# A change to a kernel

A Trainium2 kernel in raw Bass. Each change is traced through the code before it is run; then its result is given, and at the end why.

## The inputs

From the reference program:

~~~python
kernel_name = 'mk_sandwich_d1_jaxref_r4_e963f2'
_drawn_inputs = setup_inputs
def setup_inputs(seed: int=0):
    np.random.seed(seed)
    _w = jnp.asarray
    def _L0_attn_setup():
        import jax, jax.numpy as jnp
        import numpy as np
        NUM_HEADS = 32
        HIDDEN = 512
        HEAD_DIM = HIDDEN // NUM_HEADS
        BATCH = 2
        SEQ = 512
        STD = 0.02
        def _split_heads(x):
            b, s, _ = x.shape
            return x.reshape(b, s, NUM_HEADS, HEAD_DIM).transpose(0, 2, 1, 3)
        key = jax.random.key(seed)
        ks = jax.random.split(key, 9)
        def w(k):
            return jax.random.normal(k, (HIDDEN, HIDDEN), dtype=jnp.float32) * STD
        return {'hidden_states': jax.random.normal(ks[0], (BATCH, SEQ, HIDDEN), dtype=jnp.float32), 'Wq': w(ks[1]), 'bq': jnp.zeros((HIDDEN,), jnp.float32), 'Wk': w(ks[2]), 'bk': jnp.zeros((HIDDEN,), jnp.float32), 'Wv': w(ks[3]), 'bv': jnp.zeros((HIDDEN,), jnp.float32), 'Wo': w(ks[4]), 'bo': jnp.zeros((HIDDEN,), jnp.float32)}
    _L0_attn_in = _L0_attn_setup()
    def _L0_ffn_setup():
        import jax, jax.numpy as jnp
        import numpy as np
        B, S, H, I = (1, 64, 512, 1536)
        def _quantized_matmul(x, w, scale):
            wq = w.astype(jnp.float8_e4m3fn).astype(x.dtype)
            y = jnp.einsum('bsi,io->bso', x, wq)
            return y * scale
        key = jax.random.key(seed)
        ks = jax.random.split(key, 7)
        return {'x': jax.random.normal(ks[0], (B, S, H), dtype=jnp.float32), 'gate_w': jax.random.normal(ks[1], (H, I), dtype=jnp.float32) * 0.02, 'up_w': jax.random.normal(ks[2], (H, I), dtype=jnp.float32) * 0.02, 'down_w': jax.random.normal(ks[3], (I, H), dtype=jnp.float32) * 0.02, 'gate_scale': jax.random.uniform(ks[4], (I,), dtype=jnp.float32, minval=0.5, maxval=1.5), 'up_scale': jax.random.uniform(ks[5], (I,), dtype=jnp.float32, minval=0.5, maxval=1.5), 'down_scale': jax.random.uniform(ks[6], (H,), dtype=jnp.float32, minval=0.5, maxval=1.5)}
    _L0_ffn_in = _L0_ffn_setup()
    _d = {'L0_attn_hidden_states': _L0_attn_in['hidden_states'], 'L0_attn_Wq': _L0_attn_in['Wq'], 'L0_attn_bq': _L0_attn_in['bq'], 'L0_attn_Wk': _L0_attn_in['Wk'], 'L0_attn_bk': _L0_attn_in['bk'], 'L0_attn_Wv': _L0_attn_in['Wv'], 'L0_attn_bv': _L0_attn_in['bv'], 'L0_attn_Wo': _L0_attn_in['Wo'], 'L0_attn_bo': _L0_attn_in['bo'], 'L0_ffn_gate_w': _L0_ffn_in['gate_w'], 'L0_ffn_up_w': _L0_ffn_in['up_w'], 'L0_ffn_down_w': _L0_ffn_in['down_w'], 'L0_ffn_gate_scale': _L0_ffn_in['gate_scale'], 'L0_ffn_up_scale': _L0_ffn_in['up_scale'], 'L0_ffn_down_scale': _L0_ffn_in['down_scale']}
    _x0 = _d['L0_attn_hidden_states']
    _d['L0_attn_hidden_states'] = jax.random.normal(jax.random.fold_in(jax.random.key(seed), 1), (8, 512, 512), dtype=_x0.dtype)
    del _x0
    return _d
def setup_inputs(seed=0):
    import zlib
    import numpy as np
    out = dict(_drawn_inputs(seed))
    spreads = {'L0_attn_bq': (0.0, 0.8),
     'L0_attn_bk': (0.0, 0.8),
     'L0_attn_bv': (0.0, 0.1),
     'L0_attn_bo': (0.0, 0.1)}
    factors = {'L0_attn_Wq': 2.875, 'L0_attn_Wk': 2.825}
    for name, (base, spread) in spreads.items():
        noise = np.random.default_rng([zlib.crc32(name.encode()), seed]).standard_normal(out[name].shape)
        drawn = base * np.exp(spread * noise) if base else spread * noise
        out[name] = jnp.asarray(drawn.astype(out[name].dtype))
    for name, factor in factors.items():
        out[name] = (out[name] * factor).astype(out[name].dtype)
    return out
~~~

## The kernel

This version passes the check below. Parts that the changes do not touch are left out, as marked.

~~~python
from contextlib import ExitStack
import concourse.bass as bass
from concourse import mybir
F32 = mybir.dt.float32
F32R = mybir.dt.float32r
F16 = mybir.dt.float16
BF16 = mybir.dt.bfloat16
I32 = mybir.dt.int32
ALU = mybir.AluOpType
ACT = mybir.ActivationFunctionType
AX = mybir.AxisListType
P = 128
NH = 32
D = 16
GH = 4
EPS = 1e-5
SETS = 4
LEAD = 28
RING = 3
UNIT = 4096.0
IDENT, SUMS, STACKS_CLEAR, ONES, CONSTS = 2, 5, 7, 8, 8
# ... lines 22 to 29 left out
def sums(dve, n, T, width, stats, mean, spread, varpe, stat_done, step_done, half=0.5):
# ... lines 31 to 34 left out
def spreads(dve, n, T, width, stats, mean, spread, varpe, stat_done, step_done, half=0.5):
# ... lines 36 to 42 left out
def layer(nc, x, Wq, bq, Wk, bk, Wv, bv, Wo, bo, gate_w, up_w, down_w, gate_s, up_s, down_s, out):
    with ExitStack() as ctx:
        B, S, H = x.shape
        middle = nc.dram_tensor("middle_rows", [B + 1, S, H], F32, kind="Internal").ap()
        ident = ctx.enter_context(nc.sbuf_tensor("ident", [P, P], F32))
# ... lines 48 to 53 left out
def ffn_tiles(nc, ctx, B, S, H, I):
    T = S // P
    KC = H // P
    F = I // P
    sb = lambda name, shape, dt=F32: ctx.enter_context(nc.sbuf_tensor(name, shape, dt))
    ps = lambda name, shape: ctx.enter_context(nc.psum_tensor(name, shape, F32))
    sem = lambda name: ctx.enter_context(nc.semaphore(name))
# ... lines 61 to 75 left out
    f.xT_l = sb("xT_low_ffn", [P, 2, KC, S], F16)
# ... lines 77 to 84 left out
    f.w_in = {n: sem(f"{n}_weights_in") for n in ("gate", "up", "down")}
# ... lines 86 to 95 left out
def attention_pass(nc, ctx, block, ident, x, Wq, bq, Wk, bk, Wv, bv, Wo, bo, ffn_weights, ffn_scales, middle):
    B, S, H = x.shape
    T = S // P
    KC = H // P
    G = NH // GH
    O = G // 2
    STEPS = G * T
    turns = ExitStack()
    sb = lambda name, shape, dt=F32: turns.enter_context(nc.sbuf_tensor(name, shape, dt))
    keep = lambda name, shape, dt=F32: ctx.enter_context(nc.sbuf_tensor(name, shape, dt, side="right"))
    ps = lambda name, shape: turns.enter_context(nc.psum_tensor(name, shape, F32))
    sem = lambda name: ctx.enter_context(nc.semaphore(name))
# ... lines 108 to 113 stand in the diff
    x_rows = sb("x_rows", [P, T, H])
    x_res = keep("x_residual", [P, 2, H])
    y = keep("y", [P, T, H])
    xT_h = sb("xT_high", [P, KC, S], F32R)
# ... lines 118 to 124 stand in the diff
    zeros = sb("zeros", [32, 2, S], F16)
    ones = sb("ones", [P, P], F32R)
    v_one = sb("v_around_ones", [P, 2, T, NH // 2, 3, D])
    q_st = sb("q_stack", [P, SETS * 2, S], F16)
    k_st = sb("k_stack", [P, SETS * 2, S], F16)
    probs = sb("probs", [P, 2, GH, S])
    cT_h = keep("ctxT_high", [P, O, S], F32R)
    cT_l = keep("ctxT_low", [P, O, S], F32R)
    ctx_raw = keep("ctx_raw", [P, 2, S])
    ctx_odd = keep("ctx_odd_groups", [P, S])
    den = keep("denominators", [P, 2, S])
    rec = keep("reciprocals", [P, S])
    two = keep("two", [P, 1])
    maxima = sb("maxima", [P, 2, GH * T])
    max_part = sb("max_parts", [GH * T, 2, PARTS, P], F16)
    norms = {n: {k: keep(f"{k}_{n}", s) for k, s in (("stats", [P, T, 6]), ("mean", [P, T]), ("spread", [P, 3, T]),
                                                   ("varpe", [P, T]), ("rstd", [P, T]), ("offset", [P, T]))} for n in ("in", "out")}
    rot = [ps(f"maxima_scores{i}", [P, S]) for i in range(RING)]
    work = [ps(f"scores{i}", [P, S]) for i in range(RING)]
    cps = ps("contexts", [P, S])
    side = ps("side", [P, S])
    w_in = {n: sem(f"w{n}_in") for n in "qkvo"}
    b_in = sem("biases_in")
    w_split = sem("w_split")
    w_high = sem("w_high")
# ... lines 150 to 163 stand in the diff
    res_in = [sem(f"x_residual_in{i}") for i in range(2)]
    ln_stat = {n: sem(f"ln_{n}_stat") for n in ("in", "out")}
    ln_step = {n: sem(f"ln_{n}_step") for n in ("in", "out")}
# ... lines 167 to 170 left out
    side_free = sem("side_free")
# ... lines 172 to 175 left out
    qk_h = sem("qk_high_ready")
    qk_high = sem("qk_high_rounded")
    qk_l = sem("qk_low_ready")
    stack_in = [sem(f"stack_in{i}") for i in range(SETS)]
# ... lines 180 to 195 left out
    c_norm = sem("ctx_normalised")
    c_l = sem("ctx_low_ready")
    yn_ready = sem("y_normalised")
# ... lines 199 to 204 stand in the diff
        g, k = divmod(i, GH * T)
        return "s", g, k // (2 * T) * 2 + 1 - k % 2, k // 2 % T
    def rot_start(lo, hi):
        for i in range(lo, hi):
# ... lines 209 to 211 left out
    def rot_step(b, n):
        lo = LEAD + n * T
        out = [(maximum(i % MAXIMA), b + i // MAXIMA) for i in range(lo, lo + T) if b + i // MAXIMA < B]
        if lo % (GH * T) == 0:
            later, g = divmod(lo // (GH * T) - 1, G)
# ... lines 217 to 224 left out
    rot_at = {e: p for p, e in enumerate(rot_order)}
    def probs_free(s):
        return PROBS0 + s - RING + 1
    ahead = [("q", 0), ("k", 0), ("q", 1), ("k", 1), ("v", 0), ("v", 1), ("v", 2)]
# ... lines 229 to 236 left out
    NEXT = 17
    side_ends = {n: (what, i) for n, (what, i, _, last) in side_steps.items() if last == KC}
    in_turn = [i for n, i in sorted(side_ends.items()) if n < NEXT and n]
    before_turn = [i for n, i in sorted(side_ends.items()) if n >= NEXT] + [side_ends[0]]
    side_order = [(i, 0) for i in ahead + [side_ends[0]]] + [(i, 0) for i in in_turn if i[0] != "o"]
    side_order += [(i, n) for n in range(1, B) for i in before_turn + in_turn]
# ... lines 243 to 250 stand in the diff
        if b == 0 and n == 0:
            lo = 0
        return (what, i, lo, hi, later) if ((what, i), later) in side_at else (None, 0, 0, 0, 0)
    def side_end(b, n):
        item = side_ends.get(n)
# ... lines 256 to 266 stand in the diff
        for g in (2 * i - 2, 2 * i - 1):
            if g >= 0:
                engine.wait_ge(stack_in[g % SETS], filled(n, g))
            elif n > 0:
                engine.wait_ge(stack_in[g % SETS], filled(n - 1, g + G))
    def slots(g):
        s = g % SETS
        return slice(s * 2, s * 2 + 2)
# ... lines 275 to 277 left out
    I = gate_w.shape[1]
    gate_d = nc.dram_tensor("gate_rounded", [H, I], F16, kind="Internal").ap()
    up_d = nc.dram_tensor("up_rounded", [H, I], F16, kind="Internal").ap()
    down_d = nc.dram_tensor("down_rounded", [I, H], F16, kind="Internal").ap()
    w_raws, w_magic = (shift[:], factor[:, 1, :].bitcast(F32)), shift_bits[:].bitcast(F32)
    w_out = factor[:, 0, 0:H // 2].bitcast(F16)
    jobs = [(w[c * P:c * P + P, q * H:q * H + H], d[c * P:c * P + P, q * H:q * H + H])
# ... lines 285 to 301 left out
    DOWN_PARTS = 4
    shared = Shared()
    shared.ffn, shared.minus_half, shared.XS = ffn, minus_half, XS
    shared.side_free, shared.side_items = side_free, SIDES + T
# ... lines 306 to 308 left out
    def _(sp):
        def load_weight(n, W, slot):
            dst = probs[:, slot]
            if n == "o":
                v = W.rearrange("(o e j d) n -> j e d o n", o=O, e=2, j=GH)
                for j in range(GH):
                    for e in range(2):
                        lo = 32 * j + D * e
                        sp.dma_start(dst[lo:lo + D, :, :], v[j, e]).then_inc(w_in[n], 16)
            else:
                sp.dma_start(dst, W.rearrange("(c p) n -> p c n", p=P)).then_inc(w_in[n], 16)
# ... lines 320 to 355 stand in the diff
                sp.dma_start(q_st[3 + 4 * r:P:64, slots(g), :], max_part[:, g % 2, r, :]).then_inc(m_in[g % 2], 16)
        def send_rows(n, t):
            sp.wait_ge(r_ready, (n - 1) * T + t + 1)
# ... lines 359 to 363 left out
        def denominators_even(k):
# ... lines 365 to 368 left out
            for j in range(GH):
                lo = 2 * D * j
                sp.dma_start(den[lo:lo + D, slot, :], ctx_raw[lo + D:lo + 2 * D, slot, :]).then_inc(den_even, 16)
        def contexts_together(k):
            slot = k % O % 2
            sp.wait_ge(c1_out, k + 1)
            for j in range(GH):
                lo = 2 * D * j
                sp.dma_start(den[lo + D:lo + 2 * D, slot, :], ctx_odd[lo:lo + D, :]).then_inc(den_odd, 16)
            sp.wait_ge(den_even, (k + 1) * GH * 16)
# ... lines 379 to 389 stand in the diff
        load_raw(1)
        sp.wait_ge(rot_full, rot_at[("x", T - 1), 0] + 1)
        load_x(1)
        max_rows(0, 0)
        def turn(b, last):
            for n in range(STEPS):
                if n % T == 0:
                    later, g = divmod(n // T + SETS - 1, G)
                    if b + later < B:
                        if b * STEPS + n:
                            sp.wait_ge(st_full, GH * (b * STEPS + n))
# ... lines 401 to 421 stand in the diff
                if j is not None:
                    sp.wait_ge(quant, j + 1)
                    sp.dma_start(jobs[j][1], w_out).then_inc(quant_out, 16)
                    if j + 2 < len(jobs):
                        load_raw(j + 2)
                if n == 14 and last:
                    sp.wait_ge(side_free, side_at[("k", KC - 1), b] + 1)
                    sp.wait_ge(rot_free, rot_at[("x", T - 1), b] + 1)
# ... lines 430 to 435 stand in the diff
                    sp.dma_start(ffn.ds_rows[:], down_s.partition_broadcast(P)).then_inc(ffn.s_in, 16)
                if last and 15 <= n < 15 + 2 * KC:
                    name, c = ("gate", "up")[(n - 15) // KC], (n - 15) % KC
                    rows, dst = ((gate_d, ffn.gate_q), (up_d, ffn.up_q))[(n - 15) // KC]
                    sp.dma_start(dst[:, c, :], rows[c * P:c * P + P, :]).then_inc(ffn.w_in[name], 16)
                if last and 23 <= n < 23 + DOWN_PARTS:
                    part = ffn.F // DOWN_PARTS
                    blocks = slice((n - 23) * part, (n - 23) * part + part)
                    sp.dma_start(ffn.down_in[:, blocks, :], down_d.rearrange("(f p) h -> p f h", p=P)[:, blocks, :]).then_inc(ffn.w_in["down"], 16)
# ... lines 445 to 450 left out
        contexts_together(B * O - 1)
# ... lines 452 to 461 left out
    def _(pool):
        def inverse_std(name, n):
# ... lines 464 to 467 left out
            pool.tensor_tensor(a["offset"][:], a["mean"][:], a["rstd"][:], ALU.mult).then_inc(ln_offset[name], 1)
        pool.memset(ident[:], 0.0).then_inc(const_a, 1)
        pool.wait_ge(const_a, 1)
# ... lines 471 to 474 left out
        pool.memset(ones[:].bitcast(F32), 1.0).then_inc(const_a, 1)
        pool.memset(q_st[:], -UNIT).then_inc(const_a, 1)
        pool.memset(zeros[:], 0.0).then_inc(const_a, 1)
        pool.memset(v_one[:], 1.0).then_inc(const_a, 1)
        pool.wait_ge(const_a, 3)
        inverse_std("in", 0)
        def times_reciprocal(k, o):
            pool.wait_ge(den_rec, k + 1)
            pool.tensor_tensor(den[:, o % 2, :], den[:, o % 2, :], rec[:], ALU.mult).then_inc(den_one, 1)
        def normalise(k, o, last_use):
# ... lines 485 to 488 left out
            pool.tensor_tensor(den[:, o % 2, :], den[:, o % 2, :], rec[:], ALU.mult).then_inc(den_fine, 1)
            pool.wait_ge(den_fine, k + 1)
            pool.tensor_tensor(cT_h[:, o, :], ctx_raw[:, o % 2, :], den[:, o % 2, :], ALU.mult).then_inc(c_h, 1)
            pool.wait_ge(c_h, k + 1)
            pool.tensor_tensor(ctx_raw[:, o % 2, :], ctx_raw[:, o % 2, :], den[:, o % 2, :], ALU.mult).then_inc(c_norm, 1)
            pool.wait_ge(c_norm, k + 1)
            pool.tensor_tensor(cT_l[:, o, :], ctx_raw[:, o % 2, :], cT_h[:, o, :].bitcast(F32), ALU.subtract).then_inc(c_l, 1)
        def weight_sum(j):
            pool.wait_ge(magic, j + 1)
            w_raw = w_raws[j % 2]
            pool.tensor_tensor(w_raw, w_raw, w_magic, ALU.add).then_inc(summed, 1)
            pool.wait_ge(summed, j + 1)
            pool.tensor_tensor(w_raw, w_raw, w_magic, ALU.subtract).then_inc(rounded, 1)
        def weight_round(j):
            pool.wait_ge(big, j + 1)
            pool.tensor_tensor(w_magic, w_magic, w_magic, ALU.subtract).then_inc(not_number, 1)
            pool.wait_ge(not_number, j + 1)
            if j:
                pool.wait_ge(quant_out, j * 16)
            pool.tensor_tensor(w_out, w_raws[j % 2], w_magic, ALU.add).then_inc(quant, 1)
        def add_residual(n, t):
# ... lines 510 to 527 stand in the diff
            refilled(pool, n, item[1])
# ... lines 529 to 534 stand in the diff
                if before and before[0][0] in "qk":
                    parts(before[1], before[0])
                if n == 2 and b:
# ... lines 538 to 540 left out
                if n == 5 and not last:
# ... lines 542 to 544 left out
                if n == 16:
                    normalise(b * O, 0, side_at[("o", T - 1), b] + 1 if b else None)
# ... lines 547 to 549 left out
                    times_reciprocal(b * O + 1, 1)
                if n == 21:
                    normalise(b * O + 1, 1, None)
# ... lines 553 to 564 stand in the diff
                    weight_sum(j)
                j = job_at(ROUND_AT, b, n)
                if j is not None:
                    weight_round(j)
                if last and n == 27:
# ... lines 570 to 578 left out
    @block.scalar
    def _(act):
        act.sem_inc(p_full, PROBS0)
# ... lines 582 to 598 stand in the diff
        def side_high(n, item, at):
            what, i = item
            if what not in "qk":
                return
# ... lines 603 to 615 stand in the diff
            act.copy(xT_h[:, :, t * P:t * P + P], rot[p % RING][:].rearrange("p (c t) -> p c t", c=KC)).then_inc(xTh, 1)
        def normalise(name, rows, done, n, t):
            act.wait_ge(ln_offset[name], n + 1)
            act.activation(rows[:, t, :], rows[:, t, :], ACT.Identity, bias=norms[name]["offset"][:, t:t + 1],
                           scale=norms[name]["rstd"][:, t:t + 1]).then_inc(done, 1)
        def contexts_even(b, o):
# ... lines 622 to 624 left out
            act.copy(ctx_raw[:, o % 2, :], cps[:]).then_inc(c0_out, 1)
        def contexts_odd(k):
# ... lines 627 to 630 left out
            act.copy(ctx_odd[:], cps[:]).then_inc(c1_out, 1)
# ... lines 632 to 637 left out
        def invert_back(k):
            act.wait_ge(den_ln, k + 1)
            act.activation(rec[:], rec[:], ACT.Exp, scale=-1.0).then_inc(den_rec, 1)
# ... lines 641 to 657 stand in the diff
        side_high(0, ("q", 1), side_at[("q", 1), 0])
        side_high(0, ("k", 1), side_at[("k", 1), 0])
        weight_high("o")
        act.wait_ge(const_a, CONSTS)
        def turn(b, last):
            for n in range(STEPS):
                g, c = divmod(n, T)
                before = side_end(b, n - 1)
                if XT0 <= n < XT0 + T and not last:
# ... lines 667 to 674 stand in the diff
                    act.activation(probs[:, n % 2, j, :], work[(b * (GH * STEPS) + GH * n + j) % RING][:], ACT.Exp, scale=float(D) ** -0.5).then_inc(p_full, 1)
                    if j == 1 and inverted >= 0:
                        invert(inverted, inverted % O)
                    if j == 1 and refined >= 0:
                        refine(refined, refined % O)
                    if j == 3 and inverted >= 0:
                        invert_back(inverted)
# ... lines 682 to 685 left out
                if n in (6, 7, 8, 9) and not last:
# ... lines 687 to 706 left out
    def _(dve):
        dve.wait_ge(const_a, 2)
# ... lines 709 to 711 left out
        def weight_low(n):
            i = "qkvo".index(n)
            for c in range(KC):
                dve.wait_ge(w_high, i * KC + c + 1)
                src, high, dst = probs[:, i % 2, c, :], w_h[n][:, c, :].bitcast(F32), w_l[n][:, c, :]
                if n in "qk":
                    src = src.rearrange("p (a u e d) -> p a e d u", u=2, e=2, d=D)
                    high, dst = (a.rearrange("p (a e d u) -> p a e d u", u=2, e=2, d=D) for a in (high, dst))
                last = dve.tensor_tensor(dst, src, high, ALU.subtract)
            last.then_inc(w_split, 1)
        def stats(name, rows, t):
            dve.bn_stats(norms[name]["stats"][:, t, :], rows[:, t, :]).then_inc(ln_stat[name], 1)
        def moments(name, n, parts=(sums, spreads)):
            a = norms[name]
            for part in parts:
                part(dve, n, T, H, a["stats"], a["mean"], a["spread"], a["varpe"], ln_stat[name], ln_step[name], -0.5)
        def normalise(name, rows, done, n, t):
            if t == 0:
                dve.wait_ge(ln_rstd[name], n + 1)
            dve.tensor_scalar(rows[:, t, :], rows[:, t, :], norms[name]["mean"][:, t:t + 1],
                              norms[name]["rstd"][:, t:t + 1], ALU.add, ALU.mult).then_inc(done, 1)
        def take(n, item):
            what, i = item
            at = side_at[item, n]
            bank = START_BANKS[at % 3] if n == 0 and item in ahead else side
            if what == "v":
                dve.wait_ge(side_full, at + 1)
                for e in range(2):
                    dst = v_one[:, n % 2, i, :, 2 * e, :].rearrange("p (a j) d -> p a j d", j=GH)
                    src, bias = (a.rearrange("p (a e j d) -> p e a j d", e=2, j=GH, d=D)[:, e] for a in (bank[:], bv_rows[:]))
# ... lines 742 to 753 stand in the diff
                dve.wait_ge(rows_out, (n - 1) * T * 16)
            dve.tensor_tensor(y[:, t, :], (ffn.acc[:, t, :] if n == B else side[:]), bo_rows[:], ALU.add).then_inc(side_free, 1)
        def reduce_maxima(n, item):
            p = rot_at[item, n]
            bank = rot[p % RING]
            if item[0] == "s":
                _, g, j, qc = item
                at = j % 2 * 2 * T + j // 2 * T + qc
                dve.wait_ge(rot_full, p + 1)
                dve.tensor_reduce(maxima[:, g % 2, at:at + 1], bank[:], AX.X, ALU.max).then_inc(rot_free, 1)
            elif item[0] == "x":
                toks = slice(item[1] * P, item[1] * P + P)
                dve.wait_ge(xTh, n * T + item[1] + 1)
                dve.tensor_tensor(xT_l[:, :, toks], bank[:].rearrange("p (c t) -> p c t", c=KC),
                                  xT_h[:, :, toks].bitcast(F32), ALU.subtract).then_inc(rot_free, 1)
            elif item[0] == "f":
                toks = slice(item[1] * P, item[1] * P + P)
                dve.wait_ge(ffn.xTh, item[1] + 1)
                dve.scalar_tensor_tensor(ffn.xT_l[:, 0, :, toks], bank[:].rearrange("p (c t) -> p c t", c=KC), XS,
                                         ffn.xT_h[:, 0, :, toks], ALU.mult, ALU.subtract).then_inc(rot_free, 1)
            else:
                g = item[1]
                rows = bank[0:GH * T, 0:P]
                dve.wait_ge(rot_full, p + 1)
                dve.wait_ge(m_in[g % 2], MAX0 + (n * (G // 2) + g // 2) * MAXROWS)
                dve.tensor_scalar(max_part[:, g % 2, 0, :], rows, 1.0 / UNIT, None, ALU.mult).then_inc(max_step, 1)
                dve.wait_ge(max_step, n * G + g + 1)
# ... lines 781 to 799 stand in the diff
        moments("in", 0)
        for t in range(T):
            normalise("in", x_rows, xn_ready, 0, t)
# ... lines 803 to 820 stand in the diff
        take(0, ("v", 1))
        reductions(10, 16)
        take(0, ("v", 2))
        reductions(16, LEAD)
        dve.wait_ge(const_a, CONSTS)
        def first_rows():
# ... lines 827 to 830 left out
            aggregate(dve, 0, T, H, a["stats"], a["mean"], a["spread"], a["varpe"], ffn.ln_stat["in"], ffn.ln_step["in"])
            dve.wait_ge(ffn.s_in, 48)
            dve.tensor_scalar(ffn.gs[:], ffn.gs_in[:], 1.0 / XS, None, ALU.mult).then_inc(ffn.s_ready, 1)
            dve.tensor_scalar(ffn.us[:], ffn.us_in[:], 1.0 / XS, None, ALU.mult).then_inc(ffn.s_ready, 1)
        def turn(b, last):
            for n in range(STEPS):
# ... lines 837 to 840 left out
                if last and n == 27:
                    dve.wait_ge(ffn.ln_rstd["in"], 1)
                    for t in range(T):
                        dve.tensor_scalar(ffn.x_rows[:, t, :], ffn.x_rows[:, t, :], ffn.norms["in"]["mean"][:, t:t + 1],
                                          ffn.norms["in"]["rstd"][:, t:t + 1], ALU.subtract, ALU.mult).then_inc(ffn.xn_ready, 1)
                k = -1
                for item, of in items:
# ... lines 848 to 853 left out
                    if k == 1 and before and before[0][0] == "o":
                        dve.wait_ge(side_free, side_at[before] + 1)
# ... lines 856 to 865 left out
                if last and n >= STEPS - DOWN_PARTS:
                    part, i = ffn.F // DOWN_PARTS, n - STEPS + DOWN_PARTS
# ... lines 868 to 893 left out
    def _(pe):
        pe.sem_inc(pv_done, PV0)
        pe.wait_ge(const_a, IDENT)
        def product(out, left, right, first, last):
            for i, (a, c) in enumerate(((0, 0), (1, 0), (0, 1))):
                mm = pe.matmul(out, left[a], right[c], start=first and i == 0, stop=last and i == 2)
            return mm
        def side_piece(at, n, item, c):
            what, i = item
            starts = n == 0 and item in ahead
            bank = START_BANKS[at % 3] if starts else side
# ... lines 905 to 910 left out
            if what in "qk":
                mm = product(bank[:], (w_h[what][:, c, toks], w_l[what][:, c, toks]),
                             (xT_h[:, c, :], xT_l[:, c, :]), c == 0, c == KC - 1)
            elif what == "v":
                mm = product(bank[:], (xT_h[:, c, toks], xT_l[:, c, toks]),
                             (w_h["v"][:, c, :], w_l["v"][:, c, :]), c == 0, c == KC - 1)
            else:
                if c == 0:
                    pe.wait_ge(c_l, n * O)
                mm = product(ffn.acc[:, i, :] if n == B else side[:], (cT_h[:, c, toks], cT_l[:, c, toks]),
# ... lines 921 to 923 left out
        def rot_item(n, item):
            p = rot_at[item, n]
            bank = rot[p % RING]
            if p >= RING:
                pe.wait_ge(rot_free, p - RING + 1)
            if item[0] == "s":
                _, g, j, qc = item
                if j == 1 and qc == 0:
                    pe.wait_ge(stack_in[g % SETS], filled(n, g))
                s = (g % SETS) * 2 + j // 2
                half = slice(64 * (j % 2), 64 * (j % 2) + 64)
                mm = pe.matmul(bank[:], q_st[half, s, qc * P:qc * P + P], k_st[half, s, :], start=True, stop=True)
            elif item[0] in "xf":
                rows = x_rows if item[0] == "x" else ffn.x_rows
                if item[0] == "x":
                    pe.wait_ge(xn_ready, n * T + item[1] + 1)
                else:
                    pe.wait_ge(ffn.xn_ready, item[1] + 1)
                for c in range(KC):
                    mm = pe.transpose(bank[:, c * P:c * P + P], rows[:, item[1], c * P:c * P + P], ident[:])
            else:
                g = item[1]
                pe.wait_ge(rot_free, rot_at[maximum((g + 1) * GH * T - 1), n] + 1)
                mm = pe.transpose(bank[0:GH * T, 0:P], maxima[:, g % 2, :], ident[:])
            mm.then_inc(rot_full, 1)
        def score(b, n, j):
# ... lines 950 to 954 left out
            s = (g % SETS) * 2 + j // 2
            half = slice(64 * (j % 2), 64 * (j % 2) + 64)
            mm = pe.matmul(work[i % RING][:], k_st[half, s, c * P:c * P + P], q_st[half, s, :], start=True, stop=True)
            mm.then_inc(st_full, 1)
        def contexts(b, n):
            g, c = divmod(n, T)
            pe.wait_ge(p_full, PROBS0 + (b * STEPS + n + 1) * GH)
            if g == 0:
                pe.wait_ge(side_free, side_at[("v", c), b] + 1)
# ... lines 964 to 968 left out
            for j in range(GH):
                pair = slice(g % 2, g % 2 + 2)
# ... lines 971 to 981 stand in the diff
            for c in range(KC):
                side_piece(side_at[(what, i), 0], 0, (what, i), c)
        def maxima_products(lo, hi):
# ... lines 985 to 998 stand in the diff
        maxima_products(0, 5)
        whole("v", 0)
# ... lines 1001 to 1005 left out
        pe.wait_ge(side_free, side_at[("v", 1), 0] + 1)
        pe.wait_ge(o_low, KC)
        pe.wait_ge(const_a, CONSTS)
        def turn(b, last):
            for n in range(STEPS):
                items = rot_step(b, n)
                what, i, lo, hi, later = side_step(b, n)
                if items and items[0][0][0] == "x":
                    rot_item(items[0][1], items[0][0])
# ... lines 1015 to 1039 left out
def ffn_pass(nc, ctx, block, shared, ident, middle, out):
    B, S, H = out.shape
    T = S // P
    KC = H // P
    XS = shared.XS
    f = shared.ffn
    F = f.F
    gate_q, up_q, down_q, gs, us, ds_rows = f.gate_q, f.up_q, f.down_q, f.gs, f.us, f.ds_rows
    x_rows, x_res, y, xT_h, xT_l, gate, fuse, fuse_h, fuse_l = f.x_rows, f.x_res, f.y, f.xT_h, f.xT_l, f.gate, f.fuse, f.fuse_h, f.fuse_l
    norms, ring, acc = f.norms, f.ring, f.acc
    f_down_ready = f.down_ready
    w_in, s_ready, x_in, ln_stat, ln_step, ln_rstd, xn_ready, xTh = f.w_in, f.s_ready, f.x_in, f.ln_stat, f.ln_step, f.ln_rstd, f.xn_ready, f.xTh
    TURN = F - 2
    sem = lambda name: ctx.enter_context(nc.semaphore(name))
# ... lines 1054 to 1202 left out
    def _(pe):
        def transposes(n, half):
# ... lines 1205 to 1207 left out
            for c in (2 * half, 2 * half + 1):
                for t in range(T):
                    mm = pe.transpose(ring[:, half, c % 2, t * P:t * P + P], x_rows[:, t, c * P:c * P + P], ident[:])
                mm.then_inc(xT_full, 1)
        def gate_up(b, f, first):
# ... lines 1213 to 1223 left out
            for w, weight in enumerate((gate_q, up_q)):
                for c in range(KC):
                    for i, part in enumerate((xT_h, xT_l)):
                        mm = pe.matmul(ring[:, f % 2, w, :], weight[:, c, f * P:f * P + P], part[:, b % 2, c, :],
                                       start=(c == 0 and i == 0), stop=(c == KC - 1 and i == 1))
                mm.then_inc(gu_full, 1)
        def down(b, f, first):
# ... lines 1231 to 1236 left out
            for t in range(T):
                toks = slice(t * P, t * P + P)
                for i, part in enumerate((fuse_h, fuse_l)):
                    mm = pe.matmul(acc[:, t, :], part[:, f % 2, toks], down_q[:, f, :],
# ... lines 1241 to 1276 left out
~~~

## The check

Each version is built for the chip and then run in the instruction-level simulator with its race detector on. The run must end, and the outputs must be finite and agree with the reference within bounds. A version can fail by a data race, a semaphore race, a deadlock, NaN or inf, wrong values, a read of memory that it has not written, or a refusal by the build. The simulator fills memory that was never written with NaN and refuses most reads of bytes that still belong to an earlier tile. The race detector takes semaphore waits and drains, with what follows from them, as order. Queue order serves between TensorE's matmuls and transposes, except in the row-tile case below; on another engine it does not order a compute instruction's write after an earlier compute instruction's read, whatever the distance. It also counts as data races, when nothing orders them, two engines on one PSUM bank and 32-partition quadrant, reads included; two matmuls from different row tiles of one tiling mode into one bank and quadrant; and two Pool instructions in which different Q7 cores both read or both write the same 16 partitions, the cores being counted from each operand's start partition. A wait on an engine's compute instruction covers its earlier compute instructions. Most reads of SBUF or PSUM bytes last written under another tensor's name are refused, padding included.

## Change 1, to the kernel above

~~~diff
--- before.py
+++ after.py
@@ -108,6 +108,11 @@
     w_h = {n: (keep if n == "o" else sb)(f"w{n}_high", [P, KC, H], F32R) for n in "qkvo"}
     w_l = {n: (keep if n == "o" else sb)(f"w{n}_low", [P, KC, H], F32R) for n in "qkvo"}
     b_qk = keep("bias_qk", [P, 2, O])
+    b_raw = keep("bias_qk_unscaled", [P, 2, O])
+    sizes = keep("channel_squares", [P, 2, O])
+    s_shift = keep("channel_shift_small", [P, O])
+    s_steps = keep("channel_shift_steps", [P, O], I32)
+    s_qk = keep("channel_factors_qk", [P, 2, O], I32)
     bv_rows = sb("bias_v_rows", [P, H])
     bo_rows = keep("bias_o_rows", [P, H])
     minus_half = keep("minus_half", [P, T])
@@ -118,7 +123,6 @@
     xT_l = sb("xT_low", [P, KC, S], F32R)
     qkT = sb("qkT", [P, 4, S], F16)
     qk_sum = sb("qk_sum", [P, S])
-    b_row, b_turned = y[0:1, 0:2, :], y[0:1, 2:4, :]
     shift = sb("channel_shift", [P, H])
     shift_bits = sb("channel_shift_bits", [P, H], I32)
     factor = sb("channel_factors", [P, 2, H], I32)
@@ -150,14 +154,9 @@
     b_rows_in = sem("bias_qk_rows_in")
     squared = sem("squares_ready")
     sizes_full = sem("channel_squares_summed")
-    b_squared = sem("bias_squares_ready")
-    q_size_out = sem("channel_squares_q_copied")
     k_clear = sem("k_stack_cleared")
     o_low = sem("wo_low_ready")
     factor_step = sem("channel_factor_step")
-    b_scaled = sem("bias_rows_scaled")
-    q_scaled = sem("wq_scaled")
-    k_scaled = sem("wk_scaled")
     units_in = sem("stack_units_in")
     const_a = sem("constants_made")
     x_in = sem("x_in")
@@ -199,6 +198,7 @@
     r_ready = sem("row_sum_ready")
     rows_out = sem("rows_out")
     PROBS0, PV0, MAX0 = 3, 2, 16
+    FACTORS = 7
     MAXIMA = NH * T
     XT0 = 13
     def maximum(i):
@@ -243,8 +243,6 @@
     side_at = {e: p for p, e in enumerate(side_order)}
     SIDES = len(side_order)
     START_BANKS = (side, cps, work[2])
-    b_square = xT_l[0:1, 0:2, :]
-    q_size = ctx_raw[:, 0, :]
     def side_step(b, n):
         what, i, lo, hi = side_steps.get(n, (None, 0, 0, 0))
         later = b + of_next(n)
@@ -256,11 +254,8 @@
         return (item, b + of_next(n)) if item and (item, b + of_next(n)) in side_at else None
     def of_next(n):
         return 1 if n >= NEXT else 0
-    FIRST_QK = 4
-    def in_turn(n, item):
-        return n > 0 or item not in ahead
     def qk_number(n, item):
-        return (n * O + item[1]) * 2 + "qk".index(item[0]) - FIRST_QK
+        return (n * O + item[1]) * 2 + "qk".index(item[0])
     def filled(n, g):
         return (n * (G // SETS) + g // SETS + 1) * FILL
     def refilled(engine, n, i):
@@ -320,36 +315,39 @@
         def load_x(n):
             sp.dma_start(x_rows[:], x[n % B].rearrange("(t p) h -> p t h", p=P)).then_inc(x_in, 16)
         load_x(0)
-        for i, bias in enumerate((bq, bk)):
-            sp.dma_start(b_row[:, i, :], bias.rearrange("(a n) -> a n", a=1)).then_inc(b_rows_in, 16)
         load_weight("q", Wq, 0)
         load_weight("k", Wk, 1)
+        for i, bias in enumerate((bq, bk)):
+            turned = bias.rearrange("(o g u w) -> g u w o", g=2, u=2, w=2 * D)
+            for g in range(2):
+                for u in range(2):
+                    lo = 64 * g
+                    sp.dma_start(b_raw[lo + u:lo + 64:2, i, :], turned[g, u], allow_slow_non_contiguous=True).then_inc(b_rows_in, 16)
         sp.dma_start(bv_rows[:], bv.partition_broadcast(P)).then_inc(b_in, 16)
         sp.dma_start(bo_rows[:], bo.partition_broadcast(P)).then_inc(b_in, 16)
         sp.wait_ge(const_a, STACKS_CLEAR)
         sp.wait_ge(k_clear, 1)
         for r in range(PARTS):
             sp.dma_start(k_st[3 + 4 * r:P:64, :, :], q_st[2 * r:2 * r + 2, :, :]).then_inc(units_in, 16)
-        sp.wait_ge(b_scaled, 2 * O)
-        for i in range(2):
-            sp.dma_start(b_qk[:, i, :], b_turned[:, i, :], allow_slow_non_contiguous=True).then_inc(b_in, 16)
         sp.wait_ge(w_split, 1)
         load_weight("v", Wv, 0)
         sp.wait_ge(units_in, PARTS * 16)
-        def parts_made(n, item):
-            if in_turn(n, item):
-                sp.wait_ge(qk_l, qk_number(n, item) + 1)
-            else:
-                sp.wait_ge(side_free, side_at[item, n] + 1)
-        def fill(n, g):
+        def fill_zeros(g):
+            sp.dma_start(q_st[3:P:4, slots(g), :], zeros[:]).then_inc(stack_in[g % SETS], 16)
+        def fill_q(n, g):
             half = slice(64 * (g % 2), 64 * (g % 2) + 64)
-            sp.dma_start(q_st[3:P:4, slots(g), :], zeros[:]).then_inc(stack_in[g % SETS], 16)
-            parts_made(n, ("q", g // 2))
+            sp.wait_ge(qk_l, qk_number(n, ("q", g // 2)) + 1)
             for r, (part, _) in enumerate(PRODUCTS):
                 sp.dma_start(q_st[r:P:4, slots(g), :], qkT[half, part, :]).then_inc(stack_in[g % SETS], 16)
-            parts_made(n, ("k", g // 2))
+        def fill_k(n, g):
+            half = slice(64 * (g % 2), 64 * (g % 2) + 64)
+            sp.wait_ge(qk_l, qk_number(n, ("k", g // 2)) + 1)
             for r, (_, part) in enumerate(PRODUCTS):
                 sp.dma_start(k_st[r:P:4, slots(g), :], qkT[half, 2 + part, :]).then_inc(stack_in[g % SETS], 16)
+        def fill(n, g):
+            fill_zeros(g)
+            fill_q(n, g)
+            fill_k(n, g)
         def max_rows(n, g):
             sp.wait_ge(rot_free, rot_at[("t", g), n] + 1)
             for r in range(PARTS):
@@ -379,11 +377,16 @@
             for j in range(GH):
                 lo = 2 * D * j
                 sp.dma_start(ctx_raw[lo + D:lo + 2 * D, slot, :], ctx_odd[lo + D:lo + 2 * D, :]).then_inc(ctx_in, 16)
-        fill(0, 0)
-        fill(0, 1)
+        for g in range(3):
+            fill_zeros(g)
+        for g in range(2):
+            fill_q(0, g)
+        for g in range(2):
+            fill_k(0, g)
         sp.wait_ge(w_split, 2)
         load_weight("o", Wo, 1)
-        fill(0, 2)
+        fill_q(0, 2)
+        fill_k(0, 2)
         def load_raw(j):
             sp.dma_start(w_raws[j % 2], jobs[j][0]).then_inc(raw_in[j % 2], 16)
         load_raw(0)
@@ -401,21 +404,23 @@
                         fill(b + later, g)
                 if n % 8 == 5:
                     denominators_even(b * O + n // 8)
-                if n % 8 == 1 and b * O + n // 8:
+                if n % 8 == 1 and b * O + n // 8 and not (last and n > 1):
                     contexts_together(b * O + n // 8 - 1)
                 if n % T == 1:
                     later, g = divmod(n // T + 1, G)
                     if b + later < B:
                         max_rows(b + later, g)
+                if n % 8 == 1 and last and n > 1:
+                    contexts_together(b * O + n // 8 - 1)
                 if n == 6 and b:
                     load_residual(b, 0)
                     load_residual(b, 1)
-                if n == 23 and b:
+                if n == (26 if last else 23) and b:
                     load_residual(b, 2)
                     load_residual(b, 3)
                     send_rows(b, 0)
                     send_rows(b, 1)
-                if n == 27 and b:
+                if n == (30 if last else 27) and b:
                     send_rows(b, 2)
                     send_rows(b, 3)
                 j = job_at(STORE_AT, b, n)
@@ -430,6 +435,7 @@
                     sp.wait_ge(rows_out, T * 16)
                     sp.dma_start(ffn.x_rows[:], middle[1].rearrange("(t p) h -> p t h", p=P)).then_inc(ffn.x_in, 16)
                     sp.wait_ge(quant_out, len(jobs) * 16)
+                if n == 18 and last:
                     gate_s, up_s, down_s = ffn_scales
                     sp.dma_start(ffn.gs_in[:], gate_s.rearrange("(f p) -> p f", p=P), allow_slow_non_contiguous=True).then_inc(ffn.s_in, 16)
                     sp.dma_start(ffn.us_in[:], up_s.rearrange("(f p) -> p f", p=P), allow_slow_non_contiguous=True).then_inc(ffn.s_in, 16)
@@ -510,18 +516,6 @@
             pool.wait_ge(yn_ready, (n - 1) * T + t + 1)
             pool.wait_ge(res_in[t % 2], ((n - 1) * 2 + t // 2 + 1) * 16)
             pool.tensor_tensor(y[:, t, :], y[:, t, :], x_res[:, t % 2, :], ALU.add).then_inc(r_ready, 1)
-        pool.wait_ge(factor_step, 4)
-        pool.wait_ge(b_rows_in, 32)
-        for i in range(2):
-            for o in range(O):
-                row, by = (a.rearrange("p (g u e d) -> p g e d u", g=2, u=2, e=2)
-                           for a in (b_row[0:1, i, o * P:o * P + P], factor[0:1, i, o * P:o * P + P].bitcast(F32)))
-                dst = b_turned[:, i, :].rearrange("p (g e d u o) -> p o g e d u", g=2, e=2, u=2, o=O)[:, o]
-                pool.tensor_tensor(dst, row, by, ALU.mult).then_inc(b_scaled, 1)
-        for c in range(KC):
-            pool.wait_ge(w_high, 3 * KC + c + 1)
-            pool.tensor_tensor(w_l["o"][:, c, :], probs[:, 1, c, :], w_h["o"][:, c, :].bitcast(F32), ALU.subtract).then_inc(o_low, 1)
-        pool.wait_ge(const_a, CONSTS)
         def parts(n, item):
             number, part = qk_number(n, item), 2 * "qk".index(item[0])
             pool.wait_ge(side_free, side_at[item, n] + 1)
@@ -529,6 +523,12 @@
             pool.tensor_copy(qkT[:, part, :], qk_sum[:]).then_inc(qk_high, 1)
             pool.wait_ge(qk_high, number + 1)
             pool.tensor_tensor(qkT[:, part + 1, :], qk_sum[:], qkT[:, part, :], ALU.subtract).then_inc(qk_l, 1)
+        for item in ahead[:4]:
+            parts(0, item)
+        for c in range(KC):
+            pool.wait_ge(w_high, 3 * KC + c + 1)
+            pool.tensor_tensor(w_l["o"][:, c, :], probs[:, 1, c, :], w_h["o"][:, c, :].bitcast(F32), ALU.subtract).then_inc(o_low, 1)
+        pool.wait_ge(const_a, CONSTS)
         def turn(b, last):
             for n in range(STEPS):
                 before = side_end(b, n - 1)
@@ -553,12 +553,12 @@
                 if n == 22 and b:
                     add_residual(b, 0)
                     add_residual(b, 1)
-                if n == 25 and b:
+                if n == (27 if last else 25) and b:
                     add_residual(b, 2)
                     add_residual(b, 3)
-                if n == 26:
+                if n == (28 if last else 26):
                     times_reciprocal(b * O + 2, 2)
-                if n == (28 if last else 27):
+                if n == (29 if last else 27):
                     normalise(b * O + 2, 2, None)
                 j = job_at(SUM_AT, b, n)
                 if j is not None:
@@ -582,17 +582,16 @@
         act.preload_act_table_set("natural_log_exp_and_others")
         def squares(n):
             i = "qk".index(n)
-            act.wait_ge(w_in[n], 16)
             for c in range(KC):
-                act.activation((cT_h, cT_l)[i][:, c, :], probs[:, i, c, :], ACT.Square).then_inc(squared, 1)
+                src = probs[:, i, c, :].rearrange("p (a u e d) -> p a e d u", u=2, e=2, d=D)
+                dst = (cT_h, cT_l)[i][:, c, :].rearrange("p (a e d u) -> p a e d u", u=2, e=2, d=D)
+                act.activation(dst, src, ACT.Square).then_inc(squared, 1)
         def weight_high(n):
             i = "qkvo".index(n)
-            if n in "vo":
-                act.wait_ge(w_in[n], 128 if n == "o" else 16)
+            act.wait_ge(w_in[n], 128 if n == "o" else 16)
             for c in range(KC):
                 src, dst = probs[:, i % 2, c, :], w_h[n][:, c, :]
                 if n in "qk":
-                    act.wait_ge((q_scaled, k_scaled)[i], c + 1)
                     src = src.rearrange("p (a u e d) -> p a e d u", u=2, e=2, d=D)
                     dst = dst.rearrange("p (a e d u) -> p a e d u", u=2, e=2, d=D)
                 act.copy(dst, src).then_inc(w_high, 1)
@@ -603,13 +602,10 @@
             bank = START_BANKS[at % 3] if n == 0 and item in ahead else side
             act.wait_ge(side_full, at + 1)
             part = 2 * "qk".index(what)
-            if in_turn(n, item):
-                if qk_number(n, item) > 0:
-                    act.wait_ge(qk_l, qk_number(n, item))
-                act.activation(qk_sum[:], bank[:], ACT.Identity, bias=b_qk[:, part // 2, i:i + 1]).then_inc(side_free, 1)
-                return
-            refilled(act, n, i)
-            act.activation(qkT[:, part, :], bank[:], ACT.Identity, bias=b_qk[:, part // 2, i:i + 1]).then_inc(qk_h, 1)
+            if qk_number(n, item) > 0:
+                act.wait_ge(qk_l, qk_number(n, item))
+            act.activation(qk_sum[:], bank[:], ACT.Identity, bias=b_qk[:, part // 2, i:i + 1],
+                           scale=s_qk[:, part // 2, i:i + 1].bitcast(F32)).then_inc(side_free, 1)
         def turned_high(n, t):
             p = rot_at[("x", t), n]
             act.wait_ge(rot_full, p + 1)
@@ -641,17 +637,13 @@
         def refine(k, o):
             act.wait_ge(den_one, k + 1)
             act.activation(den[:, o % 2, :], den[:, o % 2, :], ACT.Identity, bias=two[:], scale=-1.0).then_inc(den_two, 1)
-        act.wait_ge(b_rows_in, 32)
-        act.activation(b_square, b_row[:], ACT.Square, scale=(H + 3.0) ** -0.5).then_inc(b_squared, 1)
-        squares("q")
-        act.wait_ge(sizes_full, 1)
-        act.copy(q_size, work[0][:]).then_inc(q_size_out, 1)
-        squares("k")
+        weight_high("q")
+        weight_high("k")
         for t in range(T):
             turned_high(0, t)
-        weight_high("q")
-        weight_high("k")
-        act.wait_ge(b_in, 64)
+        squares("q")
+        squares("k")
+        act.wait_ge(factor_step, FACTORS)
         side_high(0, ("q", 0), side_at[("q", 0), 0])
         side_high(0, ("k", 0), side_at[("k", 0), 0])
         weight_high("v")
@@ -667,8 +659,8 @@
                     turned_high(b + 1, n - XT0)
                 if before:
                     side_high(before[1], before[0], side_at[before])
-                inverted = {2: b * O - 1, 10: b * O, 20: b * O + 1, 26: b * O + 2}.get(n, -1)
-                refined = {3: b * O - 1, 11: b * O, 21: b * O + 1, 28 if last else 27: b * O + 2}.get(n, -1)
+                inverted = {2: b * O - 1, 10: b * O, 20: b * O + 1, 28 if last else 26: b * O + 2}.get(n, -1)
+                refined = {3: b * O - 1, 11: b * O, 21: b * O + 1, 29 if last else 27: b * O + 2}.get(n, -1)
                 act.wait_ge(pv_done, PV0 + b * STEPS + n - 1)
                 for j in range(GH):
                     act.wait_ge(st_full, b * (GH * STEPS) + GH * n + j + 1)
@@ -742,12 +734,6 @@
                     dve.tensor_tensor(dst, src, bias, ALU.add).then_inc((v_half, side_free)[e], 1)
             elif what == "o":
                 take_out(at, n, i)
-            else:
-                k = (n * O + i) * 2 + "qk".index(what)
-                part = 2 * "qk".index(what)
-                dve.wait_ge(qk_h, k + 1)
-                dve.scalar_tensor_tensor(qkT[:, part + 1, :], bank[:], b_qk[:, part // 2, i:i + 1], qkT[:, part, :],
-                                         ALU.add, ALU.subtract).then_inc(side_free, 1)
         def take_out(at, n, t):
             dve.wait_ge(side_full, at + 1)
             if n > 1:
@@ -781,19 +767,21 @@
                 dve.scalar_tensor_tensor(max_part[:, g % 2, 1, :], rows, 1.0 / UNIT, max_part[:, g % 2, 0, :],
                                          ALU.mult, ALU.subtract).then_inc(rot_free, 1)
         def channel_factors():
-            dve.wait_ge(q_size_out, 1)
-            dve.wait_ge(sizes_full, 2)
-            dve.tensor_tensor(shift[:], work[1][:].bitcast(I32), q_size.bitcast(I32), ALU.subtract).then_inc(factor_step, 1)
+            dve.wait_ge(b_rows_in, 8 * 16)
+            dve.scalar_tensor_tensor(sizes[:], b_raw[:], 1.0 / (H + 3.0), b_raw[:], ALU.mult, ALU.mult).then_inc(factor_step, 1)
+            dve.wait_ge(sizes_full, 1)
             dve.wait_ge(factor_step, 1)
-            dve.tensor_scalar(shift_bits[:], shift[:], 2.0 ** -25, None, ALU.mult).then_inc(factor_step, 1)
+            sums_in = work[0][:, 0:4 * O].rearrange("p (i o w) -> p i o w", i=2, w=2)[:, :, :, 0]
+            dve.tensor_tensor(sizes[:], sums_in, sizes[:], ALU.add).then_inc(factor_step, 1)
             dve.wait_ge(factor_step, 2)
+            dve.tensor_tensor(s_shift[:], sizes[:, 1, :].bitcast(I32), sizes[:, 0, :].bitcast(I32), ALU.subtract).then_inc(factor_step, 1)
+            dve.wait_ge(factor_step, 3)
+            dve.tensor_scalar(s_steps[:], s_shift[:], 2.0 ** -25, None, ALU.mult).then_inc(factor_step, 1)
+            dve.wait_ge(factor_step, 4)
             for i, sign in enumerate((1.0, -1.0)):
-                dve.tensor_scalar(factor[:, i, :], shift_bits[:], sign * 2.0 ** 23, 127.0 * 2.0 ** 23, ALU.mult, ALU.add).then_inc(factor_step, 1)
-            dve.wait_ge(factor_step, 3)
-            dve.wait_ge(factor_step, 4)
-            for i, done in enumerate((q_scaled, k_scaled)):
-                for c in range(KC):
-                    dve.tensor_tensor(probs[:, i, c, :], probs[:, i, c, :], factor[:, i, :].bitcast(F32), ALU.mult).then_inc(done, 1)
+                dve.tensor_scalar(s_qk[:, i, :], s_steps[:], sign * 2.0 ** 23, 127.0 * 2.0 ** 23, ALU.mult, ALU.add).then_inc(factor_step, 1)
+            dve.wait_ge(factor_step, 6)
+            dve.tensor_tensor(b_qk[:], b_raw[:], s_qk[:].bitcast(F32), ALU.mult).then_inc(factor_step, 1)
         dve.wait_ge(x_in, 16)
         for t in range(T):
             stats("in", x_rows, t)
@@ -803,18 +791,14 @@
         def reductions(lo, hi):
             for part, n in rot_start(lo, hi):
                 reduce_maxima(n, part)
-        channel_factors()
+        weight_low("q")
         for t in range(T):
             reduce_maxima(0, ("x", t))
-        weight_low("q")
         weight_low("k")
-        take(0, ("q", 0))
-        take(0, ("k", 0))
+        channel_factors()
         weight_low("v")
         reductions(0, 5)
-        take(0, ("q", 1))
-        take(0, ("k", 1))
-        dve.wait_ge(b_in, 64)
+        dve.wait_ge(b_in, 32)
         dve.wait_ge(const_a, ONES)
         take(0, ("v", 0))
         reductions(5, 10)
@@ -971,11 +955,15 @@
                 mm = pe.matmul(cps[32 * j:32 * j + 32, :], v_one[:, b % 2, c, g // 2 * GH + j, pair, :].rearrange("p e d -> p (e d)"),
                                probs[:, n % 2, j, :], start=(c == 0), stop=(c == T - 1))
             mm.then_inc(pv_done, 1)
-        def channel_sums(i):
-            for c in range(KC):
-                pe.wait_ge(squared, i * KC + c + 1)
-                pe.matmul(work[i][:], ones[:], (cT_h, cT_l)[i][:, c, :], start=(c == 0), stop=False)
-            pe.matmul(work[i][:], ones[0:1, :], b_square[:, i, :], start=False, stop=True).then_inc(sizes_full, 1)
+        def channel_sums():
+            for i in range(2):
+                pe.wait_ge(squared, (i + 1) * KC)
+                for o in range(O):
+                    at = 2 * (i * O + o)
+                    for c in range(KC):
+                        mm = pe.matmul(work[0][:, at:at + 2], (cT_h, cT_l)[i][:, c, o * P:o * P + P], ones[:, 0:2],
+                                       start=(c == 0), stop=(c == KC - 1))
+            mm.then_inc(sizes_full, 1)
         def whole(what, i):
             if i == 0:
                 pe.wait_ge(w_split, "qkv".index(what) + 1)
@@ -985,14 +973,10 @@
             for part, n in rot_start(lo, hi):
                 rot_item(n, part)
         pe.wait_ge(const_a, SUMS)
-        pe.wait_ge(b_squared, 1)
-        channel_sums(0)
-        rot_item(0, ("x", 0))
-        rot_item(0, ("x", 1))
-        channel_sums(1)
-        rot_item(0, ("x", 2))
-        rot_item(0, ("x", 3))
+        for t in range(T):
+            rot_item(0, ("x", t))
         whole("q", 0)
+        channel_sums()
         whole("k", 0)
         whole("q", 1)
         whole("k", 1)
~~~

### Trace

1. The hunks in order.
 - Allocations: `b_raw`, `sizes`, `s_shift`, `s_steps`, `s_qk` are added with `keep`; the views `b_row`, `b_turned` go.
 - Semaphores: `b_squared`, `q_size_out`, `b_scaled`, `q_scaled`, `k_scaled` go; `FACTORS = 7` is added; `b_square`, `q_size`, `in_turn`, `FIRST_QK` go, so `qk_number` starts at 0.
 - SP: bias loads become 8 strided DMAs into `b_raw`; `fill` is split into three parts; the start order is zeros 0..2, q 0..1, k 0..1, weight o, q 2, k 2. In the turn, `contexts_together`, residual loads, row sends and FFN scale loads move on the last turn.
 - Pool: the bias scaling goes; `parts` runs for `ahead[:4]` before `o_low`; last-turn residual and reciprocal steps shift.
 - Act: squares read raw weights, permuted; `weight_high` drops scaling; `side_high` always writes `qk_sum` with scale `s_qk`; start order changes.
 - DVE: `take` loses its q/k branch; `channel_factors` works on [P, 2, O]; order changes.
 - PE: `channel_sums` makes N=2 matmuls into `work[0]`; start order changes.

2. Growth in space. `b_raw`, `sizes`, `s_qk` have 2·O = 8 elements, 32 bytes; `s_shift` and `s_steps` 16 bytes. With O = 4 that is 128 bytes per partition, before padding. The total cannot be formed from printed lines. Growth is small.

3. Bias layout. `bias.rearrange("(o g u w) -> g u w o", g=2, u=2, w=2 * D)` has 512 = 4·2·2·32, so w = 32. The destination `b_raw[lo + u:lo + 64:2, i, :]` with lo = 64g gives 32 partitions for u = 0 (lo..lo+62) and 32 for u = 1 (lo+1..lo+63). Partition is 64g + 2w + u, with w = 16e + d. The weight permutation `(a u e d) -> a e d u` places column a·64 + e·32 + d·2 + u, and a = 2o + g. So column o·128 + 64g + 2(16e+d) + u matches the bias partition. Four (g, u) choices over two biases give 8 DMAs, 128 in all, and the wait is `8 * 16`. All 128 partitions are covered. Do two DMAs overlap bytes? The u strides interleave without overlap. The destination steps partitions in dim 0 only.

4. Squares. `src = probs[:, i, c, :].rearrange("p (a u e d) -> p a e d u")`; destination permuted the same. Each has p plus four free dims: does that exceed the operand form? `weight_high` builds the same views, `src.rearrange("p (a u e d) -> p a e d u")`, but its destination as well is five dims, and e,d merge: e stride 16, d stride 1 gives one dim of 32, so (a, ed, u) is three dims. On the destination, e stride 32 and d stride 2 merge alike. The form is therefore at most three free dims after merging, and the same view pair is used by `act.copy(dst, src)`. The output is F32R for PE. It closes.

 Does `squares` need a wait for `w_in`? Act ran `weight_high("q")` and `weight_high("k")` first, each with `act.wait_ge(w_in[n], 16)`; both are on Act. Closed.

 Could `probs` slot 0 be overwritten by V before `squares` reads it? SP does `sp.wait_ge(w_split, 1)` and then `load_weight("v", Wv, 0)` into `probs[:, 0]`. `w_split` reaches 1 when DVE ends `weight_low("q")`, which needs `w_high` ≥ KC, that is, after Act's `weight_high("q")`. In the old order Act did `squares` on q before `weight_high("q")`, so the `w_high` wait covered those reads. Now `squares("q")` comes after `weight_high("q")`, `weight_high("k")` and four `turned_high`. What orders SP's V load after `squares("q")`'s reads of `probs[:, 0, c, :]`? Printed waits on SP before it: `const_a` STACKS_CLEAR, `k_clear`, `w_split` 1. `k_clear` is set on a line left out, and is a clearing of `k_st`; the old code's position was at the start. None of these depends on `squared`.

5. The race followed by hand. DVE order: stats, moments, four normalise, `weight_low("q")`, which waits `w_high` 1..4 and increments `w_split` to 1. Act order: `weight_high("q")` (w_high 1..4), `weight_high("k")` (5..8), `turned_high` 0..3, then `squares("q")`. `turned_high(0, 0)` waits `rot_full` ≥ 1, a PE transpose that waits `xn_ready`. DVE finishes the normalise before `weight_low("q")`, and `turned_high` needs rot slot 0 to be freed: with RING 3, PE's ("x", 3) waits `rot_free` ≥ 1, which DVE's `reduce_maxima(0, ("x", 0))` gives after `weight_low("q")`. So `turned_high(0, 3)` runs only after `weight_low("q")` has been reached and passed on the DVE queue. Hence `squares("q")` necessarily begins after `w_split` is 1 or nearly so, while SP may already issue the V load. Nothing makes SP wait for `squared`. The write of `probs[:, 0]` by DMA and the read by Act `Square` have no order.

 Is SP held otherwise, by an earlier statement? `units_in` is waited after the load. `load_weight("q")` and `load_weight("k")` are plain issues. STACKS_CLEAR (7) needs Pool memsets; left-out Pool and DVE lines set `k_clear` and the rest of `const_a`. Pool passes `inverse_std("in", 0)` after `const_a` 3, and the memsets of `q_st`, `zeros`, `v_one` come before it. DVE cannot normalise before `inverse_std` has given `ln_rstd`, so those memsets precede, too. Such a wait cannot be later than `squares("q")` by these lines: no Act instruction there follows `squares`. Lines 320 to 355 of SP stand in the diff complete, so no hidden wait lies between. On line 709 to 711 DVE has left-out lines before `weight_low`, near its start; `k_clear` may be there, still before `squares`.

6. Does any schedule-independent fact save it? The values: if the V weights land before `squares("q")`, the q sums use Wv, which changes only a power-of-two channel shift, so values would hardly differ; the race remains. The detector takes waits as order, and here none exists. Slot 1: `load_weight("o", Wo, 1)` follows `w_split` 2 and `fill_k(0, 1)`, which waits `qk_l` from Pool's `parts`, after Act's `side_high`, after `factor_step` 7, which needs `sizes_full`, needing `squared` 8. Slot 1 is thus ordered; slot 0's load comes before any such wait.

7. Factor chain. `factor_step` increments: 1 sizes, 2 sum, 3 shift, 4 steps, 5 and 6 s_qk, 7 b_qk; `FACTORS = 7` agrees. `sizes[:, 0]`, a float, is viewed as I32 and subtracted, as the old code did. `scalar_tensor_tensor` on `b_raw` gives b·(1/(H+3))·b, equal to the old squared scale. Columns `at` = 0..14 take 2 each, 16 in all; `sums_in` takes 4·O = 16, w = 0. Each start=True clears the bits of the bank, but each group ends before the next opens, so finished sums keep their data; the Trainium skill's PSUM page says only bits are cleared.

 PSUM `work[0]`: START_BANKS use side, cps, `work[2]`, so no clash. A later score into `work[0]` comes after q/k fills, after `factor_step` 7.

8. Start order on PE: `whole("q", 0)` waits `w_split` 1, given by DVE. `channel_sums` waits `squared` 4 then 8, from Act after `turned_high`. Then `side_high(0, ("q", 0))` waits factors. `qk_number` 0..3 for q0,k0,q1,k1: Act waits `qk_l` ≥ number, Pool `parts` follows in the same order. `whole("q", 1)` bank is START_BANKS[2], `whole("k", 1)` index 3 returns to side; its wait is in the left-out lines. The `cT_h`, `cT_l` squares are read by PE before contexts exist. No cycle shows: `weight_high("v")` on Act stands after `side_high` k0, and DVE's `weight_low("v")` waits on it without blocking `channel_factors`, which precedes it.

9. Last-turn moves. `times_reciprocal` at 28 and `normalise` at 29 follow Act's invert at 28 and refine at 29 in the same turn; residual steps shift together (loads 26, add 27, send 30). No count disagrees in the printed lines.

10. Weighing: the factor arithmetic, bias layout and counts close. The unordered pair is Act's `Square` reads of `probs[:, 0]` against SP's V load gated on `w_split` 1 alone. It occurs early and on every schedule lacks order, since `squares("q")` was moved behind the very increment the load relies on. A data race is the forecast.

Verdict before the run: it fails with a data race (chance of passing: 6 in 100).

### Result

The version failed with a data race.

~~~text
RaceCondition: Single-core race (core 0)
READ(probs) without proper synchronization with prior op WRITE(probs) that updates wv_in to 16, but this READ only waited on wv_in >= 0. The prior op is SDMA packets on HWDGE queue of SP (qSPDynamicHW) engines 0,1,2,3,4,5,6,7,8,9,10,11,12,13,14,15 (#15 on engine 0).
Prior Instruction I-70 :  SP DMACopy wait:S[w_split]>=1 out=[dt.float32@probs_set:[[4096, 128], [512, 4], [1, 512]]] in=[dt.float32@in_L0_attn_Wv_set:[[512, 128], [65536, 4], [1, 512]]] queue=qSPDynamicHW mode=Copy oob_is_err=True cce_op=AluOpType.bypass single_packet=False ant_dge_precooked=True  update:S[wv_in]+=16
Current Instruction I-2914 : ACT Activation out=[dt.float32r@ctxT_high_set:[[2048, 128], [1, 512]]] in=[dt.float32@probs_set:[[4096, 128], [64, 8], [1, 32], [32, 2]], 0, 1, 0] func=ActivationFunctionType.Square  update:S[squares_ready]++1
~~~

## Trying a fix

Step 5 found this fault. The prior `DMACopy` is the `Wv` load, waiting `w_split` >= 1; the current Activation is `squares("q")`, its read holding no `wv_in` wait (>= 0). The repair must make that load wait for Act's KC q squares. Slot 1 is already ordered, as step 6 shows.

~~~diff
--- before.py
+++ after.py
@@ -331,4 +331,5 @@
             sp.dma_start(k_st[3 + 4 * r:P:64, :, :], q_st[2 * r:2 * r + 2, :, :]).then_inc(units_in, 16)
         sp.wait_ge(w_split, 1)
+        sp.wait_ge(squared, KC)
         load_weight("v", Wv, 0)
         sp.wait_ge(units_in, PARTS * 16)
~~~

`squared` reaches KC when all four q reads of `probs[:, 0]` are complete; the k increments follow on the same engine. Before them Act needs only Wq, Wk and the x transposes, none of which needs the V load, so no cycle arises. The retained `w_split` wait covers DVE. A hidden risk is `side_free`: DVE's v0 increment may be unordered with Act's q1 and k1 increments, depending on left-out PE waits. A pass is somewhat likelier than not. Chance of passing: 66 in 100.

The patched version failed with a semaphore race.

~~~text
SemaphoreRace: DVE (I-6240) increments semaphore 128:side_free from 4 to 5 and is not ordered after Pool (I-1690)'s wait for it >= 3, which can be met by Activation (I-2936) (incremented it to 3) and also by this update: on hardware the wait may pass after either.
~~~

### A second try, on top of the first

The first try's cause was right and the data race is gone; a fault it hid now shows. For `("q", 1)`, item 2, Pool waits `side_free` >= 3. Act's `side_high` should supply the third increment and, for `("k", 1)`, the fourth. Change 1 removed `take(0, ("q", 1))` and `take(0, ("k", 1))` from DVE, where queue order had put them before `take(0, ("v", 0))`. The v item uses bank `cps` and group 0's reductions need only q0 and k0, so DVE's fifth increment is ordered after neither and may pass Pool's wait before `qk_sum` is written. DVE must wait for four increments before it takes v0. A wait there covers q1 and k1 alike, and the later v items follow on DVE.

~~~diff
--- before.py
+++ after.py
@@ -802,4 +802,5 @@
         dve.wait_ge(b_in, 32)
         dve.wait_ge(const_a, ONES)
+        dve.wait_ge(side_free, side_at[("k", 1), 0] + 1)
         take(0, ("v", 0))
         reductions(5, 10)
~~~

The wait is for 4, which only Act's q0, k0, q1 and k1 increments can meet, so DVE's fifth follows every increment that Pool counts for 3 and 4. Act reaches k1 through PE products issued before the maxima and through Pool's `parts`; after `weight_low("v")` neither needs DVE's v0 take, so no cycle shows. Left-out waits and a further hidden fault in the last-turn moves remain the risk; passing is likely. Chance of passing: 77 in 100.

The patched version passed the check.

The run confirms both added orders together: SP's Wv load after the q squares, and DVE's v0 increment after Act's four; the patched version was not run on a chip. The patch cures both faults and keeps every part of the change. It gives up the overlap of those pairs. That group 0's reductions need only q0 and k0 leans on left-out lines of `rot_start`. The second hunk was not tested alone.

## Why change 1 failed

The deciding rule is in the check's text: a wait on an engine's compute instruction covers its earlier compute instructions. Before the change `squares("q")` stood ahead of `weight_high("q")` on Act, so the `w_split` wait covered those reads through `w_high`. The squares now come later, so they need an order of their own.

For the second fault, where each increment adds 1, an increment that a wait for at least a count did not count is safe only when it is ordered after the wait or after the increments counted. DVE's queue gave that order while DVE made all the starting increments of `side_free`. With Act making the first four, a wait has to give it.

The Trainium skill's architecture page says engines run in parallel and order only through semaphores, so on a chip the squares may read Wv. The q and k factors are reciprocal powers of two and largely cancel, so damage to the output from that is unclear (not run).

The trace in hindsight. The forecast of a data race was right, and step 5 decided it. The input pattern in the message, free counts 8, 32 and 2, also agrees with step 4's three merged dims. Step 4's "destination permuted the same" is wrong: the destination view only splits the row and keeps its order, and the message shows it as one run of 512; the conclusion about the operand form stands.

Recounted: 8 DMAs give 128, `factor_step` reaches 7, and growth is 128 bytes before padding. Step 6's remark that values "would hardly differ" is an estimate, not run; its chain for slot 1 holds, since the patched version passed with no further wait before the Wo load. Step 5 leaned on left-out lines for where `k_clear` and some `const_a` increments stand, step 8 for the bank wait of `whole("k", 1)`.

Step 8 left untested that Act and DVE now both increment `side_free` at the start, though Pool's `parts` counts on their order. Step 10's "counts close" therefore passed over a second fault. The first try's forecast named it as a risk, and its run showed it.

To carry over. When a reader of a reused buffer is moved later on its engine, check whether the increments that gate the refill still come after that read, on the same engine or through a chain of other waits; a wait covers only what is ordered ahead of the increment. When increments of one semaphore move to another engine, check also that the order which one queue gave them is still there, or that each increment a wait does not count is ordered after that wait.
